# A change to a kernel

A Trainium2 kernel in Tile. Each change is traced through the code before it is run; then its result is given, and at the end why.

## The kernel

This version passes the check below. Parts that the changes do not touch are left out, as marked.

~~~python
import math
from contextlib import ExitStack
import concourse.bass as bass
import concourse.tile as tile
from concourse import mybir
from concourse.masks import make_identity
from concourse._compat import with_exitstack
F32 = mybir.dt.float32
F32R = mybir.dt.float32r
BF16 = mybir.dt.bfloat16
U8 = mybir.dt.uint8
I32 = mybir.dt.int32
U32 = mybir.dt.uint32
AF = mybir.ActivationFunctionType
ALU = mybir.AluOpType
AX = mybir.AxisListType
PSUM = bass.MemoryType.PSUM
DRAM = bass.MemoryType.DRAM
P = 128
EPS = 1e-5
LAMBDA_INIT = 0.8 - 0.6 * math.exp(-0.3 * (1 - 1))
MASKED = -(2.0**100)
EXPERT_TILE = 256
def new(pool, shape, name, dtype=F32, **kw):
    return pool.tile(shape, dtype, name=name, tag=name, **kw)
@with_exitstack
def block_kernel(ctx: ExitStack, tc: tile.TileContext, t: dict, out: bass.AP):
    nc = tc.nc
    x = t["L0_attn_x"]
    B, S, C = x.shape
    NT = B * S
    NTILE = NT // P
    out_t = out.flatten_outer_dims().rearrange("(n p) c -> p n c", p=P)
    const = ctx.enter_context(tc.tile_pool(name="const", bufs=1))
# ... lines 35 to 38 left out
    stat = ctx.enter_context(tc.tile_pool(name="stat", bufs=1))
# ... lines 40 to 42 left out
    work = ctx.enter_context(tc.tile_pool(name="work", bufs=3))
    dp = ctx.enter_context(tc.tile_pool(name="x1", bufs=1, space=DRAM))
    x1 = new(dp, [NT, C], "x1").rearrange("(n p) c -> p n c", p=P)
    layer0(tc, t, x, x1, mv, rstd, work, ident, eps)
    w1p = ctx.enter_context(tc.tile_pool(name="w1", bufs=1, side="right"))
# ... lines 48 to 52 left out
def layer0(tc, t, x, x1, mv, rstd, work, ident, eps):
    nc = tc.nc
    B, S, C = x.shape
    NT = B * S
    NTILE, NBLK = NT // P, NT // 512
    x_t = x.flatten_outer_dims().rearrange("(n p) c -> p n c", p=P)
    E, _, M = t["L0_ffn_gate_proj_w"].shape
    MC = M // P
    GR = EXPERT_TILE
    GT = GR // P
    NJ = 2 * NT // GR + E - 1
    KC = C // P
    NS = S // P
    NTB = S // 512
    HD = 8
    NG = C // (4 * HD)
    NH = NG * 2
    DV = 2 * HD
    NRING = 9
    R = 4 * HD
    with ExitStack() as ctx:
        wp = ctx.enter_context(tc.tile_pool(name="at_w", bufs=1))
        sp = ctx.enter_context(tc.tile_pool(name="at_s", bufs=2))
        xbs = {}
        def load_x(key, blk=None):
            blk = key if blk is None else blk
            xbs[key] = new(sp, [P, 4, C], "xb")
            nc.sync.dma_start(xbs[key], x_t[:, 4 * blk : 4 * blk + 4, :])
        load_x(0)
# ... lines 82 to 89 left out
        with tc.tile_pool(name="at_wl", bufs=1) as wl:
# ... lines 91 to 139 left out
        dp = ctx.enter_context(tc.tile_pool(name="at_d", bufs=1, space=DRAM))
        ps1 = ctx.enter_context(tc.tile_pool(name="at_ps1", bufs=2, space=PSUM))
        ps2 = ctx.enter_context(tc.tile_pool(name="at_ps2", bufs=2, space=PSUM))
        psa = ctx.enter_context(tc.tile_pool(name="at_psa", bufs=1, space=PSUM))
# ... lines 144 to 155 left out
        mps = [shared.enter_context(tc.tile_pool(name="sh", bufs=1))]
        routing = ExitStack()
        rp = routing.enter_context(tc.tile_pool(name="mo_r", bufs=1))
# ... lines 159 to 161 left out
        cw = new(rp, [P, NTILE, E], "cw")
        late = new(sp, [P, 4, C], "late", bufs=1)
        xTs = {}
        def normalise(n, xb):
            xn = new(work, [P, C], "xn", bufs=4)
            nc.vector.tensor_scalar(
                xn, xb, mv[:, n, 0:1], rstd[:, n : n + 1], ALU.subtract, ALU.mult
            )
            return xn
        def prepare(blk):
            ns = slice(4 * blk, 4 * blk + 4)
            xns = []
            def norm():
# ... lines 175 to 177 left out
                for i in range(4):
                    st = new(work, [P, nc.vector.BN_STATS_DIM], "bnst")
                    nc.vector.bn_stats(st, xb[:, i, :])
                    nc.vector.bn_aggr(mv[:, 4 * blk + i, :], st)
                nc.scalar.activation(rstd[:, ns], mv[:, ns, 1], AF.Sqrt, bias=eps)
                nc.vector.reciprocal(rstd[:, ns], rstd[:, ns])
                for i in range(4):
                    xns.append(normalise(4 * blk + i, xb[:, i, :]))
                xTs[blk] = new(sp, [P, KC, 512], "xTb")
            def turn(k):
                tp = new(ps1, [P, 2, 512], "s1")[:, 0]
                for i in range(4):
                    nc.tensor.transpose(
                        tp[:, i * P : (i + 1) * P], xns[i][:, k * P : (k + 1) * P], ident
                    )
                if k % 2 == 0:
                    nc.scalar.copy(xTs[blk][:, k, :], tp)
                else:
                    nc.vector.tensor_copy(xTs[blk][:, k, :], tp)
# ... lines 197 to 209 left out
                if blk:
                    xTs.pop(blk)
                nc.vector.tensor_tensor(
                    lb[:, ns], pl, beta[:, None, :].to_broadcast([P, 4, E]), ALU.add
                )
                nc.scalar.activation(cw[:, ns], pl, AF.Tanh, scale=0.5)
            return [norm] + [lambda k=k: turn(k) for k in range(KC)] + [logits]
        def load_xT(blk):
            xTs[blk] = new(sp, [P, KC, 512], "xTb")
            nc.sync.dma_start(xTs[blk], xnT[:, :, blk * 512 : (blk + 1) * 512])
        scratch = {
            (n, b): new(dp, [2 * NH, *dims, S], f"{n}d{b}")
            for n, dims in (("q", (HD, 2)), ("k", (2, HD)))
            for b in range(B)
        }
        def project_qk(b, T):
            blk = b * NTB + T
            heads = P // HD
            def one(n, e):
                scale = 1.0 / HD if n == "q" else 1.0
                off = C if n == "k" else 0
                pt = new(ps1, [P, 2, 512], "s1")[:, 0]
                for k in range(KC):
                    nc.tensor.matmul(
                        pt,
                        wqk[:, k, off + e * P : off + (e + 1) * P],
                        xTs[blk][:, k, :],
                        start=(k == 0),
                        stop=(k == KC - 1),
                    )
                parts = new(sp, [P, 2, 512], "parts", F32R, bufs=1)
                nc.scalar.activation(parts[:, 0], pt, AF.Copy, scale=scale)
                nc.vector.scalar_tensor_tensor(
                    parts[:, 1], pt, scale, parts[:, 0].bitcast(F32), ALU.mult, ALU.subtract
                )
                dst = scratch[n, b][e * heads : (e + 1) * heads, :, :, T * 512 : (T + 1) * 512]
                for part in range(2):
                    d = dst[:, :, part] if n == "q" else dst[:, part]
                    nc.sync.dma_start(d, parts[:, part].bitcast(F32))
            return [lambda n=n, e=e: one(n, e) for e in range(KC) for n in "kq"]
        vas = {}
        def project_v(b, T):
            def one(i):
                if i == 0:
                    vas[b, T] = new(sp, [P, 4, NH, DV + 1], "va", bufs=NTB + 1)
                    nc.gpsimd.memset(vas[b, T][:, :, :, DV : DV + 1], 1.0)
                pt = new(ps1, [P, 2, 512], "s1")[:, 0]
                xT = xTs[b * NTB + T]
                for k in range(KC):
                    nc.tensor.matmul(
                        pt[:, :C],
                        xT[:, k, i * P : (i + 1) * P],
                        wv[:, k, :],
                        start=(k == 0),
                        stop=(k == KC - 1),
                    )
                nc.scalar.copy(
                    vas[b, T][:, i, :, 0:DV], pt[:, :C].rearrange("p (h d) -> p h d", d=DV)
                )
            return [lambda i=i: one(i) for i in range(4)]
        def load(grp, ch):
            b, T, g = grp["b"], grp["T"], grp["g"]
            for c in [grp["k"][ch]] + [grp["q"]] * (ch == 0):
                for u, last in users[id(c)]:
                    assert u["at"] >= grp["at"] or u.get("through", -1) >= last
            for j in range(4):
                pair, r = j // 2, 64 * (j % 2)
                kd, qd = scratch["k", b][4 * g + j], scratch["q", b][4 * g + j]
                if ch == 0:
                    qd = qd[..., T * 512 : (T + 1) * 512].rearrange("d c n -> (d c) n")
                    nc.sync.dma_start(
                        grp["q"][r : r + R, pair].bitcast(F32),
                        qd[None].to_broadcast([2, 2 * HD, 512]),
                    )
                kd = kd.rearrange("a d n -> (a d) n")[:, None]
                nc.sync.dma_start(
                    grp["k"][ch][r : r + R, pair].bitcast(F32),
                    kd[:, :, ch * 512 : (ch + 1) * 512].to_broadcast([2 * HD, 2, 512]),
                )
            if ch == 0:
                grp["mpart"] = new(sp, [P, 4, 4, NTB], "mpart")
        def first_pass(grp):
            T = grp["T"]
            pts = {}
            def scores(tt, ch, pair, i):
                last = ch == T
                width = (tt + 1) * P if last else 512
                if i:
                    pts[pair] = new(ps1, [P, 2, 512], "s1")
                pt = pts[pair]
                r = 64 * i
                nc.tensor.matmul(
                    pt[:, i, :width],
                    grp["q"][r : r + R + 1, pair, tt * P : (tt + 1) * P],
                    grp["k"][ch][r : r + R + 1, pair, :width],
                    start=True,
                    stop=not last,
                )
                if i:
                    return
                if last:
                    for half in range(2):
                        for head in range(2):
                            h = slice(64 * head, 64 * head + 64)
                            nc.tensor.matmul(
                                pt[:, head, tt * P : width],
                                halves[h, 0, half, :],
                                halves[h, 1, half, :],
                                start=False,
                                stop=half == 1,
                            )
                nc.vector.tensor_reduce(
                    grp["mpart"][:, tt, 2 * pair : 2 * pair + 2, ch : ch + 1],
                    pt[:, :, :width],
                    AX.X,
                    ALU.max,
                )
            def reduce():
                grp["mneg"] = new(sp, [P, 4, 4], "mneg")
                nc.vector.tensor_reduce(
                    grp["mneg"], grp["mpart"][:, :, :, : T + 1], AX.X, ALU.max, negate=True
                )
            def turn():
                pt = new(ps1, [P, 2, 512], "s1")[0:16, 0, :P]
                nc.tensor.matmul(
                    pt, grp["mneg"].rearrange("p t j -> p (t j)"), ident, start=True, stop=True
                )
                mrow = new(sp, [16, P], "mrow", F32R)
                nc.scalar.copy(mrow, pt)
                for j in range(4):
                    r = 64 * (j % 2) + R + 1
                    nc.sync.dma_start(
                        grp["q"][r : r + 1, j // 2].bitcast(F32), mrow[j::4].bitcast(F32)
                    )
            steps = [
                lambda tt=tt, ch=ch, pair=pair, i=i: scores(tt, ch, pair, i)
                for ch in range(T + 1)
                for tt in range(4)
                for pair in range(2)
                for i in (1, 0)
            ]
            return steps, [reduce, turn]
        def second_pass(grp):
            b, T, g = grp["b"], grp["T"], grp["g"]
            nst = 4 * T + 4
            def score(st, j):
                lo = max(0, st - 4 * T) * P
                if (g, st, j) == (0, 0, 0):
                    grp["out"]["ao"] = new(sp, [P, 4, NH, DV], "ao")
                if j == 0:
                    grp[st] = new(sp, [P, 4, 512], "pr", bufs=4)
                pr = grp[st]
                r, pair = 64 * (j % 2), j // 2
                pt = new(ps2, [P, 512], "s2")
                nc.tensor.matmul(
                    pt[:, lo:],
                    grp["k"][st // 4][r : r + R + 2, pair, (st % 4) * P : (st % 4 + 1) * P],
                    grp["q"][r : r + R + 2, pair, lo:],
                    start=True,
                    stop=True,
                )
                nc.scalar.activation(pr[:, j, lo:], pt[:, lo:], AF.Exp)
                if st >= 4 * T:
                    block = pr[:, j, lo : lo + P]
                    nc.gpsimd.affine_select(
                        out=block,
                        in_=block,
                        compare_op=ALU.is_ge,
                        fill=0.0,
                        base=0,
                        pattern=[[1, P]],
                        channel_multiplier=-1,
                    )
            def values(st):
                lo = max(0, st - 4 * T) * P
                pr = grp.pop(st)
                grp["through"] = st
                for j in range(4):
                    nc.tensor.matmul(
                        av[32 * j : 32 * j + DV + 1, lo:],
                        vas[b, st // 4][:, st % 4, 2 * g + j // 2, :],
                        pr[:, j, lo:],
                        start=(st == 0),
                        stop=(st == nst - 1),
                    )
            def copy():
                grp["avs"] = new(sp, [P, 512], "avs", bufs=1)
                nc.scalar.copy(grp["avs"], av)
            def turn():
                pt = new(ps1, [P, 2, 512], "s1")[:, 0]
                for tt in range(4):
                    nc.tensor.transpose(
                        pt[:, tt * P : (tt + 1) * P], grp["avs"][:, tt * P : (tt + 1) * P], ident
                    )
                pt = pt.rearrange("p (t j d) -> p t j d", t=4, j=4)
                r = new(sp, [P, 4, 4, 1], "r")
                nc.vector.reciprocal(r, pt[:, :, :, DV : DV + 1])
                nc.vector.tensor_scalar(r[:, :, 1::2, :], r[:, :, 1::2, :], neglam, None, ALU.mult)
                n = new(sp, [P, 4, 4, DV], "n", bufs=1)
                nc.vector.tensor_tensor(
                    n, pt[:, :, :, 0:DV], r.to_broadcast([P, 4, 4, DV]), ALU.mult
                )
                nc.gpsimd.tensor_tensor(
                    grp["out"]["ao"][:, :, 2 * g : 2 * g + 2, :], n[:, :, 0::2, :], n[:, :, 1::2, :], ALU.add
                )
            return nst, score, values, copy, turn
        def project_out(b, T, out):
            blk = b * NTB + T
            def scale():
                assert blk in stored
                xbs[blk] = late
                if blk < NBLK - 1:
                    xbs[blk] = new(sp, [P, 4, C], "xb")
                    nc.sync.dma_start(xbs[blk], x1[:, 4 * blk : 4 * blk + 4, :])
                ao = out["ao"]
                a = ao.rearrange("p n h d -> p (n h) d")
                ms = new(sp, [P, 4 * NH], "ms", bufs=1)
                for i in range(4):
                    sq = new(sp, [P, NH, DV], "sq", bufs=1)
                    nc.gpsimd.tensor_tensor(sq, ao[:, i], ao[:, i], ALU.mult)
                    nc.vector.tensor_reduce(ms[:, i * NH : (i + 1) * NH], sq, AX.X, ALU.add)
                nc.scalar.activation(ms, ms, AF.Sqrt, bias=eps, scale=1.0 / DV)
                nc.vector.reciprocal(ms, ms)
                nc.gpsimd.tensor_tensor(
                    a, a, ms[:, :, None].to_broadcast([P, 4 * NH, DV]), ALU.mult
                )
            oTs = {}
            def turn(i):
                pt = new(ps1, [P, 2, 512], "s1")
                for k in range(KC):
                    nc.tensor.transpose(
                        pt[:, 0, k * P : (k + 1) * P],
                        out["ao"][:, i].rearrange("p h d -> p (h d)")[:, k * P : (k + 1) * P],
                        ident,
                    )
                oTs[i] = new(sp, [P, KC * P], "oT", bufs=1)
                nc.scalar.copy(oTs[i], pt[:, 0, : KC * P])
            def project(i):
                pt = new(ps1, [P, 2, 512], "s1")[:, 0]
                for k in range(KC):
                    nc.tensor.matmul(
                        pt[:, :C],
                        oTs[i][:, k * P : (k + 1) * P],
                        wo[:, k, :],
                        start=(k == 0),
                        stop=(k == KC - 1),
                    )
                acc = xbs[blk][:, i, :]
                nc.vector.tensor_tensor(acc, acc, pt[:, :C], ALU.add)
                if blk == NBLK - 1:
                    statistics(4 * blk + i, acc)
            def store():
                nc.sync.dma_start(x1[:, 4 * blk : 4 * blk + 4, :], xbs.pop(blk))
                projected.add(blk)
            steps = [scale]
            for i in range(4):
                steps += [lambda i=i: turn(i), lambda i=i: project(i)]
            return steps + [store]
        stored, projected = set(), set()
        def statistics(n, acc):
            st = new(work, [P, nc.vector.BN_STATS_DIM], "bnst")
            nc.vector.bn_stats(st, acc)
            nc.vector.bn_aggr(mv[:, n, :], st)
        zero_rows = xs.rearrange("(i p j) c -> i p (j c)", p=P, i=NJ)
        zeros = new(rp, [P, GR * C // P], "zeros")
        nc.gpsimd.memset(zeros, 0.0)
        ones = new(rp, [P, P], "ones")
        nc.gpsimd.memset(ones, 1.0)
        def clear(i):
            nc.sync.dma_start(zero_rows[i], zeros)
        def route():
            r = {}
            def begin():
                r["lb"], r["cw"] = lb, cw
                r["rank"] = new(rp, [P, NTILE, E], "rank")
                nc.vector.memset(r["rank"], 0.0)
            def ranks(e):
                lb, rank = r["lb"], r["rank"]
                bef = new(rp, [P, NTILE, E], "bef")
                nc.vector.tensor_tensor(
                    bef[:, :, : e + 1],
                    lb[:, :, e : e + 1].to_broadcast([P, NTILE, e + 1]),
                    lb[:, :, : e + 1],
                    ALU.is_gt,
                )
                if e + 1 < E:
                    nc.vector.tensor_tensor(
                        bef[:, :, e + 1 :],
                        lb[:, :, e : e + 1].to_broadcast([P, NTILE, E - e - 1]),
                        lb[:, :, e + 1 :],
                        ALU.is_ge,
                    )
                nc.vector.tensor_tensor(rank, rank, bef, ALU.add)
            def counts():
                sel = new(rp, [P, NTILE, E], "bef")
                nc.vector.tensor_scalar(sel, r["rank"], 2.0, None, ALU.is_lt)
                before = new(rp, [P, P], "before")
                nc.gpsimd.affine_select(
                    out=before, in_=ones, compare_op=ALU.is_gt, fill=0.0, base=0,
                    pattern=[[1, P]], channel_multiplier=-1,
                )
# ... lines 511 to 520 left out
            def sums():
                tot, row = r["tot"], r["row"]
                upto = r["upto"] = new(rp, [P, NTILE, E], "upto")
                for e in range(E):
                    nc.vector.tensor_tensor_scan(
                        upto[:, :, e], ones[:, :NTILE], tot[:, :, e], 0.0, ALU.mult, ALU.add
                    )
                nc.vector.tensor_tensor(row, row, upto, ALU.add)
                nc.vector.tensor_tensor(row, row, tot, ALU.subtract)
# ... lines 530 to 543 left out
                tiles = new(rp, [P, E], "tiles")
# ... lines 545 to 580 left out
                nc.vector.tensor_reduce(r["at"][:, i, :], pick, AX.X, ALU.add)
# ... lines 582 to 587 left out
                    nc.vector.tensor_copy(rows_at, r["at"])
                    nc.vector.tensor_scalar(weight, weight, 0.5, 0.5, ALU.mult, ALU.add)
            return (
                [begin]
                + [lambda e=e: ranks(e) for e in range(E)]
                + [counts, sums, lists]
                + [lambda i=i: picks(i) for i in range(2)]
            )
        def scatter(n):
            if n % 4 == 0:
                load_x(("rows", n // 4), n // 4)
            xn = normalise(n, xbs["rows", n // 4][:, n % 4, :])
            for i in range(2):
                nc.gpsimd.indirect_dma_start(
                    out=xs,
                    out_offset=bass.IndirectOffsetOnAxis(ap=rows_at[:, i, n : n + 1], axis=0),
                    in_=xn,
                    in_offset=None,
                )
        routed = ExitStack()
        def to_routed():
            shared.close()
            mps[0] = routed.enter_context(tc.tile_pool(name="ex", bufs=1))
        def expert_steps():
            steps = []
            jobs = {}
            def put(visit, step, *args):
                steps.append((visit, len(steps), lambda: step(*args)))
            def load_weight(jb, names):
                mp = mps[0]
                if jb["shared"]:
                    srcs = [t[f"L0_ffn_shared_{n}_w"][0] for n in names]
                else:
                    j = jb["j"]
                    e = nc.sync.value_load(expert[0:1, j : j + 1], min_val=0, max_val=E - 1)
                    srcs = [
                        t[f"L0_ffn_{n}_proj_w"][bass.ds(e, 1)].rearrange("o k m -> (o k) m")
                        for n in names
                    ]
                for n, src in zip(names, srcs):
                    w = new(mp, [P, MC, C] if n == "down" else [P, KC, M], f"w_{n}",
                            bufs=1 if n == "down" or jb["shared"] else 2)
                    nc.sync.dma_start(w, src.rearrange("(k p) m -> p k m", p=P))
                    jb[n] = w
            def load_rows(jb):
                j = jb["j"]
                jb["x"] = new(mps[0], [P, GT, C], "x", bufs=2)
                nc.sync.dma_start(
                    jb["x"], xs[j * GR : (j + 1) * GR].rearrange("(i p) c -> p i c", p=P)
                )
            def load_columns(jb):
                j = jb["j"]
                jb["xT"] = new(mps[0], [P, KC, GR], "xT", bufs=2)
                nc.sync.dma_start(jb["xT"], xnT[:, :, j * GR : (j + 1) * GR])
            def turn(jb):
                tp = new(ps1, [P, 2, 512], "s1")[:, 0].rearrange("p (k n) -> p k n", k=KC)
                for k in range(KC):
                    for i in range(GT):
                        nc.tensor.transpose(
                            tp[:, k, i * P : (i + 1) * P], jb["x"][:, i, k * P : (k + 1) * P], ident
                        )
                jb["xT"] = new(mps[0], [P, KC, GR], "xT", bufs=2)
                nc.scalar.copy(jb["xT"], tp)
            def up(jb, m, half):
                mp = mps[0]
                if m == half == 0:
                    jb["hT"] = new(mp, [P, MC, GR], "hT")
                w = jb[("gate", "up")[half]]
                for k in range(KC):
                    nc.tensor.matmul(
                        moe[:, half, :],
                        w[:, k, m * P : (m + 1) * P],
                        jb["xT"][:, k, :],
                        start=(k == 0),
                        stop=(k == KC - 1),
                    )
                if half == 0:
                    th = new(mp, [P, GR], "th")
                    jb["tg"] = new(mp, [P, GR], "tg")
                    nc.scalar.activation(th, moe[:, 0, :], AF.Tanh, scale=0.5)
                    nc.vector.scalar_tensor_tensor(
                        jb["tg"], th, 1.0, moe[:, 0, :], ALU.add, ALU.mult
                    )
                else:
                    nc.vector.scalar_tensor_tensor(
                        jb["hT"][:, m, :], jb["tg"], 0.5, moe[:, 1, :], ALU.mult, ALU.mult
                    )
            def down(jb, i):
                for m in range(MC):
                    nc.tensor.matmul(
                        moe[:, i, :],
                        jb["hT"][:, m, i * P : (i + 1) * P],
                        jb["down"][:, m, :],
                        start=(m == 0),
                        stop=(m == MC - 1),
                    )
                if jb["shared"]:
                    c = jb["c"][:, i, :]
                    nc.vector.tensor_tensor(c, c, moe[:, i, :], ALU.add)
                    return
                if i == 0:
                    jb["y"] = new(mps[0], [P, GT, C], "y")
                nc.scalar.copy(jb["y"][:, i, :], moe[:, i, :])
            def store_rows(jb):
                j = jb["j"]
                nc.sync.dma_start(
                    ys[j * GR : (j + 1) * GR].rearrange("(i p) c -> p i c", p=P), jb["y"]
                )
            def load_base(jb):
                n = GT * jb["j"]
                if n // 4 == NBLK - 1:
                    jb["c"] = late[:, n % 4 : n % 4 + GT, :]
                else:
                    jb["c"] = new(mps[0], [P, GT, C], "c", bufs=2)
                nc.sync.dma_start(jb["c"], x_t[:, n : n + GT, :])
            def store_sum(jb):
                n = GT * jb["j"]
                if n // 4 < NBLK - 1:
                    nc.sync.dma_start(x1[:, n : n + GT, :], jb["c"])
                if n % 4:
                    stored.add(n // 4)
            order = [dict(j=j, shared=True) for j in range(NT // GR)]
            order += [dict(j=j, shared=False) for j in range(NJ)]
            v = 0
            for i, jb in enumerate(order):
                names = ("gate", "up"), ("down",)
                if not jb["shared"]:
                    if jb["j"] == 0:
                        put(v, to_routed)
                        v += 3
                    first = 2.9 if jb["j"] == 0 else 4.5
                    put(v - first, load_rows, jb)
                    put(v - first, load_weight, jb, names[0])
                    put(v - 0.5, load_weight, jb, names[1])
                    put(v - 1.1, turn, jb)
                else:
                    if jb["j"] == 0:
                        put(v - 4, load_weight, jb, names[0] + names[1])
                    else:
                        put(v, lambda jb=jb: jb.update((n, order[0][n]) for n in names[0] + names[1]))
                    put(v - 3.5, load_columns, jb)
                    put(v - 0.4, load_base, jb)
                for half in range(2):
                    for m in range(MC):
                        put(v + m + half / 2, up, jb, m, half)
                    put(v + MC + half / 2, down, jb, half)
                put(v + MC + 1.1, store_sum if jb["shared"] else store_rows, jb)
                v += 5
            return steps, v
        def gather(pair):
            n = GT * pair
            c = late[:, n % 4 : n % 4 + GT, :]
            def load():
                if n // 4 < NBLK - 1:
                    assert n // 4 in projected
                    pairs[pair] = new(mps[0], [P, GT, C], "c", bufs=2)
                    nc.sync.dma_start(pairs[pair], x1[:, n : n + GT, :])
                else:
                    pairs[pair] = c
                for i in range(GT):
                    for o in range(2):
                        y = pairs[pair, i, o] = new(mps[0], [P, C], "yr", bufs=4)
                        nc.gpsimd.indirect_dma_start(
                            out=y,
                            out_offset=None,
                            in_=ys,
                            in_offset=bass.IndirectOffsetOnAxis(
                                ap=rows_at[:, o, n + i : n + i + 1], axis=0
                            ),
                        )
            def add():
                for i in range(GT):
                    acc = pairs[pair][:, i, :]
                    for o in range(2):
                        nc.vector.scalar_tensor_tensor(
                            acc, pairs.pop((pair, i, o)), weight[:, o, n + i : n + i + 1], acc,
                            ALU.mult, ALU.add,
                        )
                    if n // 4 < NBLK - 1:
                        statistics(n + i, acc)
            def store():
                acc = pairs.pop(pair)
                if n // 4 < NBLK - 1:
                    nc.sync.dma_start(x1[:, n : n + GT, :], acc)
            return load, add, store
        pairs = {}
        LEAD, FETCH = 3, 2
        groups, at = [], 0
        for b in range(B):
            for T in range(NTB):
                for g in range(NG):
                    groups.append(dict(b=b, T=T, g=g, at=at, n=4 * T + 4))
                    at += 4 * T + 4
        users = {}
        beside = []
        def place(begin, end, steps):
            for i, step in enumerate(steps):
                beside.append((begin + (end - begin) * i / len(steps), len(beside), step))
        ring = 0
        for i, grp in enumerate(groups):
            end = grp["at"] - LEAD
            begin = groups[i - 1]["at"] - LEAD if i else end - grp["n"]
            grp["q"] = qsts[i % 4]
            grp["k"] = [kcs[(ring + c) % NRING] for c in range(grp["T"] + 1)]
            ring += grp["T"] + 1
            for c, tile_ in enumerate(grp["k"]):
                users.setdefault(id(tile_), []).append((grp, 4 * c + 3))
            users.setdefault(id(grp["q"]), []).append((grp, grp["n"] - 1))
            for ch in range(grp["T"] + 1):
                when = begin - FETCH + ch * (end - begin) / (grp["T"] + 1)
                place(when, when, [lambda grp=grp, ch=ch: load(grp, ch)])
            steps, turned = first_pass(grp)
            place(begin, end, steps)
            place(end - 0.01, end, turned[:1])
            place(end + 1, end + 1, turned[1:])
            if grp["g"] == 0:
                b, T = grp["b"], grp["T"]
                grp["out"] = {}
                before = project_qk(b, T) + project_v(b, T)
                start = begin - FETCH - 2 - 2 * len(before)
                place(start, begin - FETCH - 2, before)
                if i:
                    place(start - 3, start - 3, [lambda blk=b * NTB + T: load_xT(blk)])
            else:
                grp["out"] = groups[i - 1]["out"]
            if grp["g"] == NG - 1:
                end = grp["at"] + grp["n"]
                place(end + 5, end + 14, project_out(grp["b"], grp["T"], grp["out"]))
        place(-60, -59, prepare(0))
        for blk in range(1, NBLK):
            place(4 * blk - 7, 4 * blk - 3, prepare(blk))
        for i in range(NJ):
            place(i - 0.5, i, [lambda i=i: clear(i)])
        place(4 * NBLK - 2, 4 * NBLK + 12, route())
        for n in range(NTILE):
            begin = 4 * NBLK + 14 + 2 * n
            place(begin, begin, [lambda n=n: scatter(n)])
        begin = 4 * NBLK + 15 + 2 * NTILE
        place(begin, begin, [routing.close])
        steps, visits = expert_steps()
        for visit, _, step in sorted(steps, key=lambda x: x[:2]):
            when = 6 + 2 * visit
            when = math.floor(when) + 0.755
            place(when, when, [step])
        begin = 6 + 2 * visits + 3
        for pair in range(NTILE // GT):
            parts = gather(pair)
            when = begin + (at - 4 - begin) * pair / (NTILE / GT)
            for step, later in zip(parts, (0, 4, 5.5)):
                place(when + later, when + later, [step])
        beside.sort(key=lambda x: x[:2])
        def until(time):
            while beside and beside[0][0] <= time:
                beside.pop(0)[2]()
        with tc.manual_schedule(engines={mybir.EngineType.PE, mybir.EngineType.SP}):
            behind = []
            for grp in groups:
                nst, score, values, copy, turn = second_pass(grp)
                for st in range(nst):
                    for j in range(4):
                        until(grp["at"] + st + j / 4 + 0.01)
                        score(st, j)
                        if j == 1:
                            while len(behind) > 1:
                                behind.pop(0)()
                    def after(st=st, nst=nst, values=values, copy=copy, turn=turn, at=grp["at"]):
                        values(st)
                        if st == nst - 1:
                            copy()
                            place(at + nst + 2.75, at + nst + 3, [turn])
                            beside.sort(key=lambda x: x[:2])
                    behind.append(after)
            for after in behind:
                after()
            until(math.inf)
        routed.close()
def load_layer1(tc, t, pool, ident):
    nc = tc.nc
    DI, N = t["L1_attn_A_log"].shape
    C = t["in_projT"].shape[0]
    R = t["dt_projT"].shape[0]
    KC, DC = C // P, DI // P
    F = t["L1_ffn_k1"].shape[0]
    FC = F // P
    w = {}
    w["in"] = new(pool, [P, KC, 2 * DI], "w_in")
    nc.sync.dma_start(w["in"], t["in_projT"].rearrange("(k p) e -> p k e", p=P))
    w["xp"] = new(pool, [P, DC, R + 2 * N], "w_xp")
    nc.sync.dma_start(w["xp"], t["x_projT"].rearrange("(k p) e -> p k e", p=P))
    w["dt"] = new(pool, [R, DI], "w_dt")
    nc.sync.dma_start(w["dt"], t["dt_projT"])
    w["out"] = new(pool, [P, DC, C], "w_out")
    nc.sync.dma_start(w["out"], t["out_projT"].rearrange("(k p) e -> p k e", p=P))
    w["conv"] = new(pool, [P, DC, 4], "w_conv")
    nc.sync.dma_start(w["conv"], t["L1_attn_conv_w"].rearrange("(k p) o j -> p k (o j)", p=P))
    for name, src in (("conv_b", "conv_b"), ("dt_b", "dt_proj_b")):
        w[name] = new(pool, [P, DC, 1], f"w_{name}")
        nc.sync.dma_start(w[name], t[f"L1_attn_{src}"].rearrange("(k p o) -> p k o", p=P, o=1))
    w["D"] = new(pool, [P, DC, P], "w_D")
    NQ, NS = DI // 32, P // 32
    w["A"] = new(pool, [P, NQ * N // NS], "w_A")
    w["sel"] = new(pool, [P, 32], "w_sel")
    nc.vector.tensor_reduce(w["sel"], ident.rearrange("p (r s) -> p r s", s=NS), AX.X, ALU.add)
    ss = new(pool, [P, 3], "w_ss")
    for i in range(3):
        nc.sync.dma_start(ss[:, i : i + 1], t[f"L1_ffn_s{i}"].partition_broadcast(P))
    sign = new(pool, [P, 2], "w_sign")
    nc.scalar.activation(sign, ss[:, 0:2], AF.Sign)
    nc.scalar.activation(ss[:, 0:2], ss[:, 0:2], AF.Abs, scale=2.0)
    w["s"] = new(pool, [P, 1], "w_s")
    nc.vector.tensor_tensor(w["s"], ss[:, 0:1], ss[:, 1:2], ALU.mult)
    nc.vector.tensor_tensor(w["s"], w["s"], ss[:, 2:3], ALU.mult)
    twice = new(pool, [P, 2, 2], "w_twice")
    for i, k in enumerate((2.0, -1.0)):
        nc.vector.tensor_scalar(twice[:, :, i], sign, k, None, ALU.mult)
    w["f0"] = new(pool, [P, KC, F], "w_f0", F32R)
    w["f1"] = new(pool, [P, FC, F], "w_f1", F32R)
    w["f2"] = new(pool, [P, FC, C], "w_f2")
    with tc.tile_pool(name="bits", bufs=2) as bp:
        d = new(bp, [P, DC, 1], "d", bufs=1)
        nc.sync.dma_start(d, t["L1_attn_D_skip"].rearrange("(k p o) -> p k o", p=P, o=1))
        al = new(bp, [P, NQ, N], "al", bufs=1)
        for b in range(NQ):
            src = t["L1_attn_A_log"][32 * b : 32 * b + 32]
            nc.sync.dma_start(al[:, b, :], src[:, None, :].to_broadcast([32, NS, N]))
        own = new(bp, [P, NS], "own", bufs=1)
        nc.vector.tensor_reduce(own, ident.rearrange("p (r s) -> p s r", s=NS), AX.X, ALU.add)
        al = al.rearrange("p b (g s) -> p (b g) s", s=NS)
        nc.vector.tensor_tensor(
            al, al, own[:, None, :].to_broadcast([P, NQ * N // NS, NS]), ALU.mult
        )
        nc.vector.tensor_reduce(w["A"], al, AX.X, ALU.add)
        nc.scalar.activation(w["A"], w["A"], AF.Exp)
        nc.vector.tensor_scalar(w["A"], w["A"], -1.0, None, ALU.mult)
        for k in range(DC):
            nc.vector.tensor_scalar(w["D"][:, k, :], ident, d[:, k, :], None, ALU.mult)
        b0 = new(bp, [P, 2 * KC, F], "b0", U8, bufs=1)
        nc.scalar.dma_start(b0, t["L1_ffn_k0"].rearrange("(k p) f -> p k f", p=P))
        for k in range(KC):
            df = new(bp, [P, F], "df")
            nc.vector.tensor_tensor(df, b0[:, k, :], b0[:, KC + k, :], ALU.subtract)
            nc.vector.tensor_scalar(w["f0"][:, k, :], df, twice[:, 0, 0:1], None, ALU.mult)
        for name, src in (("f1", "L1_ffn_k1"), ("f2", "L1_ffn_k2")):
            n = w[name].shape[2]
            by = (twice[:, 1, 0:1], twice[:, 1, 1:2]) if name == "f1" else (2.0, -1.0)
            bits = t[src].rearrange("(k p) f -> p k f", p=P)
            for h in range(0, FC, 4):
                b1 = new(bp, [P, 4, n], f"b{name}", U8)
                nc.scalar.dma_start(b1, bits[:, h : h + 4, :])
                nc.gpsimd.tensor_scalar(
                    w[name][:, h : h + 4, :], b1, *by, ALU.mult, ALU.add
                )
    return w
def layer1(tc, t, B, S, x1, shift, rstd, work, ident, w, out_t):
    nc = tc.nc
    DI, N = t["L1_attn_A_log"].shape
    R = t["dt_projT"].shape[0]
    C = t["in_projT"].shape[0]
    KC, DC = C // P, DI // P
    F = w["f1"].shape[2]
    FC = F // P
    L = 512
    NSEG = S // L
    Q = 32
    NS = P // Q
    NG = N // NS
    NU = DC * NG * 2
    with ExitStack() as ctx:
        xp = ctx.enter_context(tc.tile_pool(name="l1_x", bufs=1))
        up = ctx.enter_context(tc.tile_pool(name="l1_u", bufs=2))
        fp = ctx.enter_context(tc.tile_pool(name="l1_f", bufs=1))
        dp = ctx.enter_context(tc.tile_pool(name="l1_d", bufs=2, space=DRAM))
        psa = ctx.enter_context(tc.tile_pool(name="l1_psa", bufs=2, space=PSUM))
        psy = ctx.enter_context(tc.tile_pool(name="l1_psy", bufs=1, space=PSUM))
        psf = ctx.enter_context(tc.tile_pool(name="l1_psf", bufs=1, space=PSUM))
        halves = new(psf, [P, 2, 256], "f")
        psm = ctx.enter_context(tc.tile_pool(name="l1_psm", bufs=2, space=PSUM))
        ASIDE = (3, 5, 7, 9, 11, 13, 15, 17, 19, 21, 23, 29)
        one = new(xp, [P, 1], "one")
        nc.gpsimd.memset(one, 1.0)
        beside = []
        count = [0]
        def place(time, step, *args):
            beside.append((time, count[0], lambda: step(*args)))
            count[0] += 1
        def until(time):
            while beside and beside[0][0] <= time:
                beside.pop(0)[2]()
        def load(sg):
            sg["acc"] = new(xp, [P, 4, C], "acc", bufs=2)
            n = 4 * sg["seg"]
            nc.sync.dma_start(sg["acc"], x1[:, n : n + 4, :])
        def norm(sg):
            sg["xn"] = []
            for i in range(4):
                n = 4 * sg["seg"] + i
                xn = new(work, [P, C], "xn", bufs=4)
                nc.scalar.activation(
                    xn, sg["acc"][:, i, :], AF.Identity,
                    scale=rstd[:, n : n + 1], bias=shift[:, n : n + 1],
                )
                sg["xn"].append(xn)
        def turn(sg, k):
            if k == 0:
                sg["xT"] = new(xp, [P, KC, L], "xT", bufs=2)
            tp = sg["m"] = new(psm, [P, L], "m")
            for i in range(4):
                nc.tensor.transpose(
                    tp[:, i * P : (i + 1) * P], sg["xn"][i][:, k * P : (k + 1) * P], ident
                )
        def turned(sg, k):
            nc.scalar.copy(sg["xT"][:, k, :], sg["m"])
        def project_in(sg, c):
            pt = new(psm, [P, L], "m")
            for k in range(KC):
                nc.tensor.matmul(
                    pt, w["in"][:, k, c * P : (c + 1) * P], sg["xT"][:, k, :],
                    start=(k == 0), stop=(k == KC - 1),
                )
            return pt
        def conv_in(sg, c):
            sg["xc", c] = project_in(sg, c)
        def conv_last(sg, c, before):
            pt = sg["xc", c]
            xs = sg["xs", c] = new(xp, [P, L], "xs", bufs=6)
            k = 0 if before is None else 3
            nc.scalar.activation(xs[:, k:], pt[:, k:], AF.Copy, scale=w["conv"][:, c, 3:4])
            if c == 0:
                sg["tail"] = new(xp, [P, DC, 3], "tail", bufs=2)
            nc.scalar.activation(
                sg["tail"][:, c, :], pt[:, L - 3 :], AF.Copy, scale=w["conv"][:, c, 0:1]
            )
# ... lines 1020 to 1036 left out
        def silu(sg, c0):
            for c in range(c0, c0 + 2):
                xs = sg["xs", c]
                nc.scalar.activation(xs, xs, AF.Silu, bias=w["conv_b"][:, c, :])
        def project_x(sg):
            pt = sg["m"] = new(psm, [P, L], "m")[: R + 2 * N]
            for c in range(DC):
                nc.tensor.matmul(
                    pt, w["xp"][:, c, :], sg["xs", c], start=(c == 0), stop=(c == DC - 1)
                )
        def projected_x(sg):
            sg["xd"] = new(xp, [R + 2 * N, L], "xd")
            nc.scalar.copy(sg["xd"], sg["m"])
            sg["bc"] = new(dp, [N, 2, L], "bcd")
            nc.sync.dma_start(sg["bc"].rearrange("s o l -> o s l"), sg["xd"][R:, :])
            sg["dtd"] = new(dp, [2, DC, Q, 4, L], "dtd")
        def load_bc(sg, g):
            bc = sg["bc", g] = new(xp, [P, 2, L], f"bc{g}")
            src = sg["bc"][NS * g : NS * (g + 1)].rearrange("s o l -> s (o l)")
            nc.sync.dma_start(
                bc.rearrange("p o l -> p (o l)"), src[None].to_broadcast([Q, NS, 2 * L])
            )
        def project_dt(sg, c):
            pt = sg["e1", c] = new(psm, [P, L], "m")
            nc.tensor.matmul(
                pt, w["dt"][:, c * P : (c + 1) * P], sg["xd"][0:R, :], start=True, stop=True
            )
        def dt_parts(sg, c):
            pt = sg["e1", c]
            e, d = new(xp, [P, L], "e"), new(xp, [P, L], "d", bufs=2)
            sg["e", c], sg["d", c] = e, d
            nc.scalar.activation(e, pt, AF.Abs, bias=w["dt_b"][:, c, :])
            nc.scalar.activation(d, pt, AF.Relu, bias=w["dt_b"][:, c, :])
        def dt_exp(sg, c):
            e = sg["e", c]
            nc.scalar.activation(e, e, AF.Exp, scale=-1.0)
            nc.scalar.activation(sg["e1", c], e, AF.Identity, bias=one)
        def dt_log(sg, c):
            sg["lg", c] = new(xp, [P, L], "lg", bufs=2)
            nc.scalar.activation(sg["lg", c], sg["e1", c], AF.Ln)
        def dt_rest(sg, c):
            e, e1 = sg["e", c], sg["e1", c]
            nc.vector.scalar_tensor_tensor(e, e1, 1.0, e, ALU.subtract, ALU.subtract)
        def dt_sum(sg, c):
            d = sg["d", c]
            nc.gpsimd.tensor_tensor(d, d, sg["lg", c], ALU.add)
            nc.gpsimd.tensor_tensor(d, d, sg["e", c], ALU.subtract)
            dx = sg["lg", c]
            nc.gpsimd.tensor_tensor(dx, d, sg["xs", c], ALU.mult)
        def store_dt(sg, c):
            for o, src in enumerate((sg["d", c], sg["lg", c])):
                nc.sync.dma_start(sg["dtd"][o, c].rearrange("r b l -> b r l"), src)
            sg["stored", c] = True
        def load_dt(sg, c, half, o):
            assert sg["stored", c]
            name = ("dtr", "dxr")[o]
            r = sg[name, c, half] = new(xp, [P, 2, L], name, bufs=3)
            src = sg["dtd"][o, c, :, 2 * half : 2 * half + 2].rearrange("r b l -> r (b l)")
            nc.sync.dma_start(
                r.rearrange("p i l -> p (i l)"), src[:, None, :].to_broadcast([Q, NS, 2 * L])
            )
        def project_z(sg, c):
            sg["pz", c] = project_in(sg, DC + c)
        def gate(sg, c0):
            for c in range(c0, c0 + 2):
                sg["z", c] = new(xp, [P, L], "z", bufs=4)
                nc.scalar.activation(sg["z", c], sg.pop(("pz", c)), AF.Silu)
        def gated(sg, c):
            z = sg["z", c]
            nc.vector.tensor_tensor(z, sg.pop(("y", c)), z, ALU.mult)
        def project_out(sg, i):
            pt = sg["out", i] = new(psm, [P, L], "m")[:, :C]
            for c in range(DC):
                nc.tensor.matmul(
                    pt, sg["z", c][:, i * P : (i + 1) * P], w["out"][:, c, :],
                    start=(c == 0), stop=(c == DC - 1),
                )
        def projected_out(sg, i):
            acc = sg["acc"][:, i, :]
            nc.vector.tensor_tensor(acc, acc, sg["out", i], ALU.add)
            if i == 3:
                n = 4 * sg["seg"]
                nc.sync.dma_start(out_t[:, n : n + 4, :], sg["acc"])
        def sign_network(sg, begin):
            h = {}
            order = [0]
            def half_bank():
                order[0] += 1
                return halves[:, order[0] % 2, :]
            def x_high(half):
                h["x"] = new(fp, [P, KC, 2, 256], "xhl", F32R)
                nc.scalar.copy(
                    h["x"][:, :, 0, :], sg["xT"][:, :, half * 256 : half * 256 + 256]
                )
            def x_low(half):
                x = sg["xT"][:, :, half * 256 : half * 256 + 256]
                nc.gpsimd.tensor_tensor(
                    h["x"][:, :, 1, :], x, h["x"][:, :, 0, :].bitcast(F32), ALU.subtract
                )
            def multiply(src, dst, wname, nk, m):
                if m == 0:
                    h[dst] = (
                        new(fp, [P, FC, 2, 256], dst, F32R) if dst == "h1" else new(fp, [P, FC, 256], dst)
                    )
                pt = h["p", dst, m] = half_bank()
                for k in range(nk):
                    for part in range(2):
                        nc.tensor.matmul(
                            pt, w[wname][:, k, m * P : (m + 1) * P], h[src][:, k, part, :],
                            start=(k + part == 0), stop=(k + 1 + part == nk + 1),
                        )
            def high(dst, m):
                hi = h[dst][:, m, :] if dst == "h2" else h[dst][:, m, 0, :]
                nc.scalar.activation(hi, h["p", dst, m], AF.Relu)
            def low(dst, m):
                hi = h[dst][:, m, 0, :]
                nc.vector.scalar_tensor_tensor(
                    h[dst][:, m, 1, :], h["p", dst, m], 0.0, hi.bitcast(F32), ALU.max, ALU.subtract
                )
            def last(i):
                pt = h["p", i] = half_bank()[:, :C]
                for k in range(FC):
                    nc.tensor.matmul(
                        pt, h["h2"][:, k, i * P : (i + 1) * P], w["f2"][:, k, :],
                        start=(k == 0), stop=(k == FC - 1),
                    )
            def add(half, i):
                acc = sg["acc"][:, 2 * half + i, :]
                nc.vector.scalar_tensor_tensor(acc, h["p", i], w["s"], acc, ALU.mult, ALU.add)
            times = [0.6 * m for m in range(FC)] + [5.3 + 1.1 * m for m in range(FC)] + [13.9, 15.2]
            for half in range(2):
                for i in range(2 * FC + 2):
                    t = begin + NU / 2 * half + times[i]
                    if i == 0:
                        place(t - 2, x_high, half)
# ... lines 1172 to 1228 left out
        tiles = {}
        def begin_u(n):
            if n >= len(units):
                return
            sg, c, g, half = units[n]
            u = new(up, [P, 2, L], "u", bufs=5)
            tiles[n] = [u]
            nc.gpsimd.tensor_tensor(
                u, sg["dxr", c, half], sg["bc", g][:, 0:1, :].to_broadcast([P, 2, L]), ALU.mult
            )
        def begin_a(n):
            if n >= len(units):
                return
            sg, c, g, half = units[n]
            a = new(psa, [P, 2, L], "a")
            tiles[n].append(a)
            for i in range(2):
                k = (4 * c + 2 * half + i) * NG + g
                nc.scalar.activation(
                    a[:, i, :], sg["dtr", c, half][:, i, :], AF.Exp, scale=w["A"][:, k : k + 1]
                )
        def accumulate(n):
            sg, c, g, _ = units[n]
            if g == 0:
                y = sg["y", c] = new(psy, [P, L], "y")
                nc.tensor.matmul(y, w["D"][:, c, :], sg["xs", c], start=True, stop=False)
            for j in range(4):
                u = tiles[n + j // 2][0]
                nc.tensor.matmul(
                    sg["y", c][Q * j : Q * (j + 1), :], w["sel"], u[:, j % 2, :],
                    start=False, stop=(g == NG - 1),
                )
            del tiles[n], tiles[n + 1]
# ... lines 1262 to 1301 left out
_AS_IS = [
# ... lines 1303 to 1308 left out
_TRANSPOSED = {
# ... lines 1310 to 1315 left out
def kernel(**inputs):
# ... lines 1317 to 1323 left out
    laid["gamma_rows"] = np.tile(given["L0_attn_gamma"], 8).reshape(128, 1)
# ... lines 1325 to 1329 left out
    for k, a in laid.items():
        a = np.ascontiguousarray(a)
        arrays[f"in_{k}"] = a
        args[k] = nc.dram_tensor(
# ... lines 1334 to 1336 left out
    out = nc.dram_tensor("out", shape, F32, kind="ExternalOutput").ap()
# ... lines 1338 to 1342 left out
~~~

## The check

Each version is built for the chip and then run in the instruction-level simulator with its race detector on. The run must end, and the outputs must be finite and agree with the reference within bounds. A version can fail by a data race, a semaphore race, a deadlock, NaN or inf, wrong values, a read of memory that it has not written, or a refusal by the build. The simulator fills memory that was never written with NaN and refuses most reads of bytes that still belong to an earlier tile. Tile gives a tile its slot at its first write; tiles of one tag take their slots in the order in which the code first writes them, while other ready work may be reordered; a deadlock over slots is found when the kernel is built.

## Change 1, to the kernel above

~~~diff
--- before.py
+++ after.py
@@ -357,7 +357,7 @@
                 if (g, st, j) == (0, 0, 0):
                     grp["out"]["ao"] = new(sp, [P, 4, NH, DV], "ao")
                 if j == 0:
-                    grp[st] = new(sp, [P, 4, 512], "pr", bufs=4)
+                    grp[st] = new(sp, [P, 4, 512], "pr", bufs=3)
                 pr = grp[st]
                 r, pair = 64 * (j % 2), j // 2
                 pt = new(ps2, [P, 512], "s2")
@@ -740,13 +740,13 @@
             def load():
                 if n // 4 < NBLK - 1:
                     assert n // 4 in projected
-                    pairs[pair] = new(mps[0], [P, GT, C], "c", bufs=2)
+                    pairs[pair] = new(mps[0], [P, GT, C], "c", bufs=4)
                     nc.sync.dma_start(pairs[pair], x1[:, n : n + GT, :])
                 else:
                     pairs[pair] = c
                 for i in range(GT):
                     for o in range(2):
-                        y = pairs[pair, i, o] = new(mps[0], [P, C], "yr", bufs=4)
+                        y = pairs[pair, i, o] = new(mps[0], [P, C], "yr", bufs=8)
                         nc.gpsimd.indirect_dma_start(
                             out=y,
                             out_offset=None,
@@ -826,14 +826,14 @@
         place(begin, begin, [routing.close])
         steps, visits = expert_steps()
         for visit, _, step in sorted(steps, key=lambda x: x[:2]):
-            when = 6 + 2 * visit
+            when = 6 + 2.15 * visit
             when = math.floor(when) + 0.755
             place(when, when, [step])
-        begin = 6 + 2 * visits + 3
+        begin = 6 + 2.15 * visits + 3
         for pair in range(NTILE // GT):
             parts = gather(pair)
             when = begin + (at - 4 - begin) * pair / (NTILE / GT)
-            for step, later in zip(parts, (0, 4, 5.5)):
+            for step, later in zip(parts, (0, 3, 4.5)):
                 place(when + later, when + later, [step])
         beside.sort(key=lambda x: x[:2])
         def until(time):
~~~

### Trace

1. Hunks in order.
 (a) Tag `pr` in pool `sp`: `bufs=4` to `3`, shape [P,4,512].
 (b) Gather tag `c` in pool `ex`: 2 to 4 slots.
 (c) Gather tag `yr` in `ex`: 4 to 8 slots.
 (d) Expert steps: `6 + 2.15 * visit`, same floor and +0.755. This moves the steps that use `moe`, `s1`, weights, `xT`, `c`.
 (e) Gather `begin` uses the same factor.
 (f) Gather add and store move to +3 and +4.5.

2. `pr`: can three slots hold? At st=0 and 1 nothing is popped, so `behind`=[0,1]. At st=2, j=0 writes pr2 (third slot); j=1 runs `while len(behind) > 1`, emitting values(0). At st=3, j=0 writes pr3 into slot 0, and values(0) is already earlier in the PE order. In general, score(s,0) needs values(s-3), emitted at (s-1, j=1). `behind` survives a group change, so the first trips of a later group count the same. The last two `after` calls allocate no `pr`. Three slots suffice.

3. Space: `turn` rearranges 512 columns as `(k n)` with n=GR=256, so KC=2 and C=256. `pr` frees 4·512·4 = 8192 bytes. `c` adds 2·(2·256·4)=4096 and `yr` adds 4·1024=4096. The sum is zero while `ex` is open, and lower before that.

4. Sizes for the timetable are not printed. As a working set, B=2, S=2048, E=8, MC=4 give NT=4096, NBLK=8, NTILE=32, `at`=8·(4+8+12+16)·2=640, 16 shared jobs, NJ=39, visits=80+3+195=278. The old begin was 565, which fits before 636; the new one is 6+597.7+3=606.7.

5. Does the floor alter order among the expert steps? They are sorted by visit, floor is monotone, and ties fall to `len(beside)`. Their mutual order is unchanged. Two negative visits move earlier: -4 goes from -1.245 to -2.245 (weights), and -3.5 (`load_columns`) goes from -0.245 to -1.245. Block 0 was prepared at -60..-59, so its columns exist. Later blocks get no less time.

6. `assert blk in stored`: job 1's store is at visit 10.1, time 27.755; project_out(0) starts at 32+5=37. Block 1: visit 20.1, 49.2 against 101. Block 7: visit 80.1, about 178 against 645. All hold.
 `to_routed` is at 178.755, after `routing.close` at 32+15+64=111.

7. `s1` has two slots, PE order is fixed, and `scores` holds one tile from i=1 until i=0. Can a moved expert `turn` trap it? Expert turn j=0: visit 81.9, 182.085, so 182.755. The group at 192 has begin 177 and spacing 12/64=0.1875: i=1 at 182.625, i=0 at 182.8125. The second-pass turn of the group ending at 180 falls at 182.75. So two extra `s1` tiles come inside one window, which looks like a slot cycle.

8. Following it: the second-pass tile B is read by DVE `reciprocal` and `tensor_tensor`, which need no later PE work, so B's slot frees and the expert tile can take that one, if slots come from a free set. The original has the same shape: at time 7, scores index 8 (i=1) of the group at 12, then `project_qk` for the group at 32 (start 5, steps of 2), then `prepare(3)` turn(1) at 4·3-7+2=7, with i=0 only at 7.25. Its first extra tile is likewise drained by ACT and DVE alone. A free-slot allocator admits both; no cycle is shown.

9. Gather: the last `store_rows` is at visit 278.1, 603.755, before 606.7, so every `ys` store precedes the reads. Pair spacing is 29.3/16=1.83. Loads come at 0, 1.83, 3.66; add at 3; store at 4.5. `yr`: two pairs, 8 tiles, fits 8. `c`: three live, fits 4. A slot is reused only after an add or store already emitted.

10. `assert n // 4 in projected`: block 6 ends at 512 and its store is by 526; pair 12 loads at about 629. For `late`, pair 15 loads at 634.2 and adds at 637.2, before project_out(7) from 645, whose `statistics` must see the sum. It does.

11. New operands: none; engines and memories are unchanged. `prepare` and `route` are partly left out but not moved.

12. Weighing: counts, space and asserts close. The riskiest place is the `s1` window at 182.75, closed by `turn`'s own DVE readers freeing the slot. The remaining doubt is the assumed sizes. The forecast is that the version passes.

Verdict before the run: it passes the check (chance of passing: 82 in 100).

### Result

The version passed the check. It also gave the right result on a Trainium2 chip.

## Why change 1 passed

A near version deadlocked:

~~~text
DeadlockException: Deadlock detected!
Tile c_26673 (needed by I-26674, InstDMACopy from kernel.py::744) is waiting for a slot of tag 'c' (without tag= or offset=, a tile's tag is its name) of pool 'ex' (bufs=2); all of that tag's slots are held by c_26531, c_26608.
Tile yr_26759 (needed by I-26762, InstDMACopy from kernel.py::750) is waiting for a slot of tag 'yr' (without tag= or offset=, a tile's tag is its name) of pool 'ex' (bufs=4); all of that tag's slots are held by yr_26675, yr_26679, yr_26683, yr_26687.
If the tiles on a line above must be live at the same time, raise bufs= for their tag or give some of them another tag.
  line 1338, in kernel: with tile.TileContext(nc) as tc:
~~~

From that version to this one:

~~~diff
--- before.py
+++ after.py
@@ -358,5 +358,5 @@
                     grp["out"]["ao"] = new(sp, [P, 4, NH, DV], "ao")
                 if j == 0:
-                    grp[st] = new(sp, [P, 4, 512], "pr", bufs=4)
+                    grp[st] = new(sp, [P, 4, 512], "pr", bufs=3)
                 pr = grp[st]
                 r, pair = 64 * (j % 2), j // 2
@@ -741,5 +741,5 @@
                 if n // 4 < NBLK - 1:
                     assert n // 4 in projected
-                    pairs[pair] = new(mps[0], [P, GT, C], "c", bufs=2)
+                    pairs[pair] = new(mps[0], [P, GT, C], "c", bufs=4)
                     nc.sync.dma_start(pairs[pair], x1[:, n : n + GT, :])
                 else:
@@ -747,5 +747,5 @@
                 for i in range(GT):
                     for o in range(2):
-                        y = pairs[pair, i, o] = new(mps[0], [P, C], "yr", bufs=4)
+                        y = pairs[pair, i, o] = new(mps[0], [P, C], "yr", bufs=8)
                         nc.gpsimd.indirect_dma_start(
                             out=y,
@@ -834,5 +834,5 @@
             parts = gather(pair)
             when = begin + (at - 4 - begin) * pair / (NTILE / GT)
-            for step, later in zip(parts, (0, 4, 5.5)):
+            for step, later in zip(parts, (0, 3, 4.5)):
                 place(when + later, when + later, [step])
         beside.sort(key=lambda x: x[:2])
~~~

The place most likely to break is `gather`. `load` and `store` both go through `nc.sync`, and `tc.manual_schedule(engines={mybir.EngineType.PE, mybir.EngineType.SP})` keeps SP in code order. If a third pair's `load` stands before the first pair's `store`, a two-slot `c` tag cannot free a slot.

The near version did that. With the trace's assumed sizes, pairs are (636 − 606.7)/16 = 1.83 apart: the third load falls at 3.66, the first store at 5.5. Its message shows c_26673 waiting at the DMA copy while c_26531 and c_26608 hold both slots. The `yr` wait likely follows: the four held `yr` tiles are numbered just after c_26673, so their `add` needs that tile.

Here `bufs=4` for `c` and the delays `(0, 3, 4.5)` put the fifth load at 7.33, after the store at 4.5. For `yr`, `bufs=8` holds two pairs, and the third load at 3.66 follows the add at 3.

With the factor 2 and the same sizes, spacing was 71/16 = 4.44, so the third load at 8.88 followed the store at 5.5; that protected two slots.

The rule is from the code (fixed SP order) and the message (slots held).

The trace in hindsight. Step 9 decided it: three `c` tiles live against 4 slots, 8 `yr` against 8, each reuse after an emitted add or store. It did not test the old 2 and 4 slots at the new spacing.

Step 6 is false in "20.1, 49.2 against 101": 6 + 2.15·20.1 = 49.215, which the floor and 0.755 make 49.755; the assert still holds.

Step 12 ranked the `s1` window as riskiest, while the near run broke at `c` and `yr`.

Step 4's B, S, E and MC are assumed, and the times in steps 6 to 10 rest on them; step 5's shifts do not, but it leans on left-out `prepare` lines. Step 8 leaves free-set allocation as a condition that it does not prove. The pass shows this build found no `s1` cycle.

To carry over. When a change compresses a load, add, store timetable on a queue kept in code order, count the loads emitted before the first store and compare that count with the tag's `bufs`.
